# A change to a kernel

A Trainium2 kernel in raw Bass. Each change is traced through the code before it is run; then its result is given, and at the end why.

## The inputs

The reference program's inputs, by name, type and shape:

~~~text
x: float32 [32, 128, 2048]
cond_128: float32 [32, 128]
fside_S_0: float32 [128]
L0_cond_weight: float32 [128, 32, 9]
L0_cond_c_weight: float32 [128, 128]
L1_cond_W0: float32 [128, 128]
L1_cond_b0: float32 [128]
L1_cond_W1: float32 [128, 128]
L1_cond_b1: float32 [128]
L1_cond_W2: float32 [128, 8]
L1_cond_b2: float32 [8]
L1_cond_weight: float32 [8, 128, 128, 1]
L1_cond_bias_k: float32 [8, 128]
L2_cond_W0: float32 [128, 128]
L2_cond_b0: float32 [128]
L2_cond_W1: float32 [128, 128]
L2_cond_b1: float32 [128]
L2_cond_W2: float32 [128, 8]
L2_cond_b2: float32 [8]
L2_cond_weight: float32 [8, 128, 128, 1]
L2_cond_bias_k: float32 [8, 128]
L3_cond_weight: float32 [128, 32, 9]
L3_cond_c_weight: float32 [128, 128]
~~~

## The kernel

This version passes the check below. Parts that the changes do not touch are left out, as marked.

~~~python
from contextlib import ExitStack
import concourse.bass as bass
from concourse import mybir
F32 = mybir.dt.float32
F32R = mybir.dt.float32r
ALU = mybir.AluOpType
ACT = mybir.ActivationFunctionType
AX = mybir.AxisListType
N, C, L = 32, 128, 2048
G = 4
GC = C // G
TAPS, PAD = 9, 4
PH = C // GC
S = L // PH
SHIFTS = TAPS + PH - 1
TURNS = 3 * SHIFTS
K = 8
D = 128
DMA = 16
RELAY = G * DMA
ATT = 2 * K
BIAS = 2 * G + 1
def conditioned_residual_kernel(nc, x, cond, side, conv0_w, ctx0_w, mix1, mix2, conv3_w, ctx3_w, out):
    ctx = ExitStack()
    with ctx:
        def sb(name, shape, dt=F32):
            return ctx.enter_context(nc.sbuf_tensor(name, shape, dt))
        def sem(name):
            return ctx.enter_context(nc.semaphore(name))
        x_in = [sb(f"x_in{i}", [C, L]) for i in range(2)]
        x_planes = sb("x_planes", [C, PH, S])
        x_hi = [sb(f"x_hi{i}", [C, PH, S + 2], F32R) for i in range(2)]
        x_lo = [sb(f"x_lo{i}", [C, PH, S + 2], F32R) for i in range(2)]
        y_hi = sb("y_hi", [C, G, S], F32R)
        y_lo = sb("y_lo", [C, G, S], F32R)
        z_hi = sb("z_hi", [C, PH, S + 2], F32R)
        z_lo = sb("z_lo", [C, PH, S + 2], F32R)
        out_taps = sb("out_taps", [C, G, S])
        out_planes = sb("out_planes", [C, PH, S])
        out_sb = [sb(f"out_sb{i}", [C, L]) for i in range(2)]
        taps_hi = [sb(f"taps_hi{l}", [C, SHIFTS, C], F32R) for l in range(2)]
        taps_lo = [sb(f"taps_lo{l}", [C, SHIFTS, C], F32R) for l in range(2)]
        mix1_w = sb("mix1_w", [C, K, C])
        mix2_wT = sb("mix2_wT", [C, K, C])
        mat1 = sb("mat1", [C, C])
        mat2T = sb("mat2T", [C, C])
        acc1 = sb("acc1", [C, C])
        acc2 = sb("acc2", [C, C])
        prod = sb("prod", [C, 2, C], F32R)
        mix_w = [sb(f"mix_w{i}", [C, G, 2, C], F32R) for i in range(2)]
        att_tab = sb("att_tab", [C, N, ATT])
        agg = sb("agg", [C, 2, N])
        bias_tab = sb("bias_tab", [C, N, BIAS])
        ident = sb("ident", [C, C])
        fold = sb("fold", [C, GC])
        ones = sb("ones", [GC, C])
        o0, o1 = out_sb[0], out_sb[1]
        conv_in = [o0[:, 288 * l:288 * l + GC * TAPS].rearrange("o (c k) -> o c k", k=TAPS) for l in range(2)]
        side_groups = o0[0:G, 576:576 + GC]
        side_steps = o0[0:GC, 608:608 + G * N].rearrange("o (g n) -> o g n", g=G)
# ... lines 61 to 75 stand in the diff
        mix2_in = out_taps[:, 0:G // 2, :].rearrange("o g (k i) -> o (g k) i", i=C)
        soft = sb("soft", [N, 64])
        att_exp = [soft[:, K * l:K * l + K] for l in range(2)]
        att = [soft[:, 16 + K * l:16 + K * l + K] for l in range(2)]
        att_max = [soft[:, 32 + l:33 + l] for l in range(2)]
        att_sum = [soft[:, 34 + l:35 + l] for l in range(2)]
        att_inv = [soft[:, 36 + l:37 + l] for l in range(2)]
        attT_sb = sb("attT_sb", [K, 2, N])
        spread = sb("spread", [N, N, 2 * K])
        ps = ctx.enter_context(nc.psum_tensor("ps", [C, 8, 512], F32))
        conv_w_in = [sem(f"conv_w_in{l}") for l in range(2)]
        ctx_w_in = [sem(f"ctx_w_in{l}") for l in range(2)]
# ... lines 88 to 91 left out
        side_steps_done = sem("side_steps_done")
        hidden_w_in = [sem(f"hidden_w_in{m}") for m in range(2)]
        hidden_b_in = sem("hidden_b_in")
        key_w_in = sem("key_w_in")
        key_b_in = sem("key_b_in")
        bias_k_in = sem("bias_k_in")
        mix1_arrived = sem("mix1_arrived")
        mix2_arrived = sem("mix2_arrived")
        ident_step = sem("ident_step")
# ... lines 101 to 108 stand in the diff
        condT_done = sem("condT_done")
        ctxT_psum = sem("ctxT_psum")
        ctx_rep_done = sem("ctx_rep_done")
        gelu_tables = sem("gelu_tables")
        bias_psum = sem("bias_psum")
        bias_tab_done = sem("bias_tab_done")
        hidden_psum = sem("hidden_psum")
        hidden_done = sem("hidden_done")
        logits_psum = sem("logits_psum")
        max_done = sem("max_done")
        exp_done = sem("exp_done")
# ... lines 120 to 126 left out
        agg_done = sem("agg_done")
        mixed_psum = sem("mixed_psum")
        mixed_step = sem("mixed_step")
        mix2T_psum = sem("mix2T_psum")
        mix2T_done = sem("mix2T_done")
        halo_done = sem("halo_done")
# ... lines 133 to 135 left out
        x_loaded = [sem(f"x_loaded{i}") for i in range(2)]
        x_planed = sem("x_planed")
        x_hi_done = sem("x_hi_done")
        x_lo_done = sem("x_lo_done")
        conv0_done = sem("conv0_done")
        y_hi_done = sem("y_hi_done")
        y_lo_done = sem("y_lo_done")
        mats_step = sem("mats_step")
        prod_done = sem("prod_done")
        prod_hi_done = sem("prod_hi_done")
        prod_lo_done = sem("prod_lo_done")
        mix_w_spread = [sem(f"mix_w_spread{i}") for i in range(2)]
        mix_done = sem("mix_done")
        z_hi_done = sem("z_hi_done")
        z_lo_done = sem("z_lo_done")
# ... lines 151 to 159 left out
        def wait(eng, s, value):
            if not isinstance(value, int) or value > 0:
                eng.wait_ge(s, value)
        class Step:
            def __init__(self, half, parity):
                self.half, self.parity, self.i = half, parity, 2 * half + parity
            def has(self, d):
                return not isinstance(self.half, int) or 0 <= self.i + d < N
            def at(self, i):
                return isinstance(self.half, int) and self.i == i
            def par(self, d):
                return (self.parity + d) % 2
            def pair(self, d):
                return self.half + (self.parity + d) // 2
        LOOP = (1, (N - 4) // 2)
        ALL = [Step(i // 2, i % 2) for i in range(N + 1)]
# ... lines 176 to 191 stand in the diff
                b = t.i + d
                sp.wait_ge(x_planed, b - 1)
                sp.dma_start(x_in[t.par(d)][:, :], x[b]).then_inc(x_loaded[t.par(d)], DMA)
            def relay_out(t, d):
                b = t.i + d
                sp.wait_ge(out_act, 2 * (b + 1))
                sp.wait_ge(out_dve, 2 * (b + 1))
                wait(sp, out_woven, b)
                for g in range(G):
                    sp.dma_start(out_planes[rows(g), :, :], out_taps[:, g, :])\
                      .then_inc(out_relaid, DMA)
            def store(t, d):
                b = t.i + d
                sp.wait_ge(out_woven, b + 1)
                sp.dma_start(out[b], out_sb[t.par(d)][:, :]).then_inc(out_stored[t.par(d)], DMA)
            def spread_mix_w(t, d):
                b = t.i + d
                sp.wait_ge(prod_hi_done, b + 1)
                sp.wait_ge(prod_lo_done, b + 1)
                wait(sp, mix_done, PH * (b - 1))
                for p in range(PH):
                    sp.dma_start(mix_w[t.par(d)][rows(p), :, :, :].rearrange("o g h z -> o g (h z)").bitcast(F32),
                                 prod[:, :, :].rearrange("m h z -> m (h z)").bitcast(F32))\
                      .then_inc(mix_w_spread[t.par(d)], DMA)
            def one(t):
                if t.has(-2) and not t.at(N + 1):
                    relay_out(t, -2)
                if t.has(4):
                    load_x(t, 4)
                if t.has(-2) and not t.at(N + 1):
                    store(t, -2)
                if t.has(1):
                    spread_mix_w(t, 1)
            sp.dma_start(conv_in[0], conv0_w).then_inc(conv_w_in[0], DMA)
# ... lines 226 to 233 stand in the diff
            load_x(zero, 3)
            spread_mix_w(zero, 0)
            for t in ALL:
                one(t)
            b = N - 1
            for g in range(G):
                if g < 2:
                    sp.wait_ge(out_act, 2 * b + g + 1)
                else:
                    sp.wait_ge(out_dve, 2 * b + g - 1)
                if g == 0:
                    sp.wait_ge(out_woven, b)
                sp.dma_start(out_planes[rows(g), :, :], out_taps[:, g, :])\
                  .then_inc(last_relaid[g], DMA)
            for h in range(2):
                sp.wait_ge(last_woven[h], 1)
                sp.dma_start(out[b, :, h * L // 2:(h + 1) * L // 2], out_sb[b % 2][:, h * L // 2:(h + 1) * L // 2])\
                  .then_inc(out_stored[b % 2], DMA)
            sp.wait_ge(out_stored[0], DMA * (N // 2))
            sp.wait_ge(out_stored[1], DMA * (N // 2 + 1))
        @block.gpsimd
        def _(pool):
            def plane_x(t, d):
                b = t.i + d
                pool.wait_ge(x_loaded[t.par(d)], DMA * (t.pair(d) + t.par(d)))
                pool.wait_ge(x_lo_done, b)
                pool.wait_ge(x_hi_done, b)
                pool.tensor_copy(x_planes[:, :, :], x_in[t.par(d)][:, :].rearrange("c (s p) -> c p s", p=PH))\
                    .then_inc(x_planed, 1)
            def weave_out(t, d):
                b = t.i + d
                pool.wait_ge(out_relaid, RELAY * (b + 1))
                wait(pool, out_stored[t.par(d)], DMA * t.pair(d))
                pool.tensor_copy(out_sb[t.par(d)][:, :].rearrange("c (s p) -> c p s", p=PH), out_planes[:, :, :])\
                    .then_inc(out_woven, 1)
            def one(t):
                if t.has(2):
                    plane_x(t, 2)
                if t.has(-2) and not t.at(N + 1):
                    weave_out(t, -2)
            pool.memset(ident[:, :], 0.0).then_inc(ident_step, 1)
            pool.wait_ge(ident_step, 1)
# ... lines 276 to 301 stand in the diff
        @block.scalar
        def _(act):
            def high_x(t, d):
                b, p = t.i + d, t.par(d)
                act.wait_ge(x_planed, b + 1)
                wait(act, conv0_done, G * (b - 1))
                act.activation(x_hi[p][:, :, 1:S + 1], x_planes[:, :, :], ACT.Copy).then_inc(x_hi_done, 1)
            def high_y(t):
                b = t.i
                for g in range(G):
                    act.wait_ge(conv0_done, G * b + g + 1)
                    act.activation(y_hi[:, g, :], ps[:, bank(t, 0) + g, :], ACT.Identity,
                                   bias=bias_tab[:, b, g:g + 1]).then_inc(y_hi_done, 1)
            def high_z(t):
                b = t.i
                if t.at(0):
                    act.wait_ge(bias_tab_done, 3)
                for h in range(2):
                    act.wait_ge(mix_done, PH * b + 2 * h + 2)
                    k = bank(t, 0) + 2 * h
                    act.activation(z_hi[:, 2 * h:2 * h + 2, 1:S + 1], ps[:, k:k + 2, :], ACT.Identity,
                                   bias=bias_tab[:, b, 2 * G:BIAS]).then_inc(z_hi_done, 1)
            def evac_out(t, d):
                b = t.i + d
                wait(act, out_relaid, RELAY * b)
                for g in range(2):
                    act.wait_ge(conv3_done, G * b + g + 1)
                    act.activation(out_taps[:, g, :], ps[:, bank(t, d) + g, :], ACT.Identity,
                                   bias=bias_tab[:, b, G + g:G + g + 1]).then_inc(out_act, 1)
            def weave_last(h):
                s = slice(0, S // 2)
                act.activation(out_sb[1][:, 0:L // 2].rearrange("c (s p) -> c p s", p=PH), out_planes[:, :, s],
# ... lines 334 to 349 stand in the diff
                               ACT.Copy).then_inc(mix2T_done, 1)
# ... lines 351 to 403 stand in the diff
                act.wait_ge(last_relaid[g], DMA)
            act.wait_ge(out_stored[1], DMA * (N // 2 - 1))
            weave_last(0)
        @block.vector
        def _(dve):
            def low_x(t, d):
                b, p = t.i + d, t.par(d)
                dve.wait_ge(x_hi_done, b + 1)
                dve.tensor_tensor(out=x_lo[p][:, :, 1:S + 1], in0=x_planes[:, :, :],
                                  in1=x_hi[p][:, :, 1:S + 1].bitcast(F32), op=ALU.subtract).then_inc(x_lo_done, 1)
            def low_y(t):
                b = t.i
                for g in range(G):
                    dve.wait_ge(y_hi_done, G * b + g + 1)
                    dve.scalar_tensor_tensor(out=y_lo[:, g, :], in0=ps[:, bank(t, 0) + g, :],
                                             scalar=bias_tab[:, b, g:g + 1],
                                             in1=y_hi[:, g, :].bitcast(F32), op0=ALU.add, op1=ALU.subtract)\
                       .then_inc(y_lo_done, 1)
            def low_z(t):
                b = t.i
                for h in range(2):
                    dve.wait_ge(z_hi_done, 2 * b + h + 1)
                    k = bank(t, 0) + 2 * h
                    dve.scalar_tensor_tensor(out=z_lo[:, 2 * h:2 * h + 2, 1:S + 1], in0=ps[:, k:k + 2, :],
                                             scalar=bias_tab[:, b, 2 * G:BIAS],
                                             in1=z_hi[:, 2 * h:2 * h + 2, 1:S + 1].bitcast(F32),
                                             op0=ALU.add, op1=ALU.subtract).then_inc(z_lo_done, 1)
            def evac_out(t, d):
                b = t.i + d
                wait(dve, out_relaid, RELAY * b)
                for g in range(2, G):
                    dve.wait_ge(conv3_done, G * b + g + 1)
                    dve.tensor_scalar(out_taps[:, g, :], ps[:, bank(t, d) + g, :],
                                      bias_tab[:, b, G + g:G + g + 1], None, ALU.add).then_inc(out_dve, 1)
            def mix_matrices(t, d):
                b = t.i + d
                wait(dve, prod_done, b)
                for k in range(K):
                    for l, (w, mat, acc) in enumerate(((mix1_w, mat1, acc1), (mix2_wT, mat2T, acc2))):
                        src, dst = (acc, mat) if k % 2 else (mat, acc)
                        if k:
                            dve.wait_ge(mats_step, 2 * K * b + 2 * (k - 1) + l + 1)
                        inputs = [w[:, k, :], (src if k else ident)[:, :]]
                        o = dst[:, :]
                        if l == 0 and k == K - 1:
                            inputs = [a.rearrange("m (g o) -> m g o", g=G) for a in inputs]
                            o = o.rearrange("m (o g) -> m g o", g=G)
                        dve.scalar_tensor_tensor(out=o, in0=inputs[0], scalar=att_tab[:, b, K * l + k:K * l + k + 1],
                                                 in1=inputs[1], op0=ALU.mult, op1=ALU.add).then_inc(mats_step, 1)
            def split_product(t, d):
                b = t.i + d
                dve.wait_ge(prod_done, b + 1)
                wait(dve, mix_w_spread[t.par(d - 1)], RELAY * (t.pair(d - 1) + 1) if not (t.at(-d)) else 0)
                at = prod_at(t, d)
                dve.tensor_copy(prod[:, 0, :], at).then_inc(prod_hi_done, 1)
                dve.wait_ge(prod_hi_done, b + 1)
                dve.tensor_tensor(out=prod[:, 1, :], in0=at, in1=prod[:, 0, :].bitcast(F32), op=ALU.subtract)\
# ... lines 461 to 487 stand in the diff
                if t.has(2):
# ... lines 489 to 512 stand in the diff
                dve.wait_ge((x0_high, x_hi_done)[h], 1)
# ... lines 514 to 527 stand in the diff
                dve.wait_ge(att_step, 2 * l + 1)
                dve.tensor_scalar(att[l], att_exp[l], att_inv[l], None, ALU.mult).then_inc(att_step, 1)
            dve.wait_ge(att_step, 4)
            dve.tensor_tensor(out=spread[:, :, :],
# ... lines 532 to 547 stand in the diff
            mix_matrices(zero, 0)
# ... lines 549 to 559 stand in the diff
            dve.wait_ge(agg_done, 1)
            for l in range(2):
# ... lines 562 to 569 stand in the diff
            for g in range(G):
                dve.wait_ge(last_relaid[g], DMA)
            dve.wait_ge(out_stored[1], DMA * (N // 2 - 1))
            dve.tensor_copy(out_sb[1][:, L // 2:L].rearrange("c (s p) -> c p s", p=PH), out_planes[:, :, S // 2:S])\
               .then_inc(last_woven[1], 1)
        @block.tensor
# ... lines 576 to 583 stand in the diff
                        if n == TURNS - 1:
                            tile.then_inc(done, 1)
# ... lines 586 to 595 stand in the diff
                    pe.wait_ge(z_lo_done, 2 * (b + 1))
                conv_turns(bank(t, d), 1, z_hi, z_lo, conv3_done, turns)
            def product(t, d):
                b = t.i + d
                pe.wait_ge(mats_step, 2 * K * (b + 1))
                if not (t.at(-d) or t.at(1 - d)):
                    pe.wait_ge(y_lo_done, G * b)
                pe.matmul(prod_at(t, d), mat1[:, :], mat2T[:, :], start=True, stop=True).then_inc(prod_done, 1)
            def mix(t):
                b, w = t.i, mix_w[t.par(0)]
                pe.wait_ge(y_lo_done, G * (b + 1))
                pe.wait_ge(mix_w_spread[t.par(0)], RELAY * (t.half + 1))
                if t.has(1) and not t.at(0):
                    pe.wait_ge(prod_lo_done, b + 2)
                n = 0
                for g in range(G):
                    for h, a in ((0, y_hi), (0, y_lo), (1, y_hi)):
                        for p in range(PH):
                            tile = pe.matmul(ps[:, bank(t, 0) + p, :], w[rows(p), g, h, :], a[rows(p), g, :],
                                             start=(n == 0), stop=(n == 3 * G - 1))
                            if n == 3 * G - 1:
                                tile.then_inc(mix_done, 1)
# ... lines 618 to 624 stand in the diff
                if t.has(1) and not t.at(0):
                    product(t, 1)
                if t.has(-1):
# ... lines 628 to 644 stand in the diff
                    last = pe.transpose(ps[:, 4 + h, 128 * k:128 * k + 128], mix2_in[:, 4 * h + k, :], ident[:, :])
# ... lines 646 to 654 stand in the diff
                pe.wait_ge(repeat_done, 2)
                pe.wait_ge(side_steps_done, 1)
                for l in range(2):
                    pe.matmul(ps[:, 7, 256 + 128 * l:384 + 128 * l], repeat[l],
                              side_steps.rearrange("o g n -> o (g n)"), start=True, stop=False)
                    for g in range(G):
                        o = ps[:, 7, 256 + 128 * l + N * g:256 + 128 * l + N * g + N]
                        last = pe.matmul(o, ctx_rep[l][:, 128 * g:128 * g + 128], condT, start=False,
# ... lines 663 to 677 stand in the diff
                pe.wait_ge(key_w_in, 2 * DMA)
                pe.wait_ge(key_b_in, 2 * DMA)
                for l in range(2):
                    o = ps[0:N, 6, 192 + K * l:192 + K * l + K]
# ... lines 682 to 711 stand in the diff
            pe.wait_ge(attT_done, 1)
            pe.wait_ge(bias_k_in, 2 * DMA)
            for l in range(2):
# ... lines 715 to 727 stand in the diff
            for t in ALL[2 * LOOP[1]:]:
                one(t)
_INS = ['x', 'cond_128', 'fside_S_0', 'L0_cond_weight', 'L0_cond_c_weight',
# ... lines 731 to 752 left out
~~~

## The check

Each version is built for the chip and then run in the instruction-level simulator with its race detector on. The run must end, and the outputs must be finite and agree with the reference within bounds. A version can fail by a data race, a semaphore race, a deadlock, NaN or inf, wrong values, a read of memory that it has not written, or a refusal by the build. The simulator fills memory that was never written with NaN and refuses most reads of bytes that still belong to an earlier tile.

## Change 1, to the kernel above

~~~diff
--- before.py
+++ after.py
@@ -61,15 +61,16 @@
         repeat = [o0[0:GC, 736 + C * l:736 + C * l + C] for l in range(2)]
         mixed_terms = o0[:, 1024:1024 + N * K].rearrange("c (n k) -> c n k", k=K)
         mixed_sum = o0[:, 1280:1280 + N]
-        ctx_rep = [o1[:, 512 * l:512 * l + 512] for l in range(2)]
-        mlp_w = [[o1[:, 1024 + 256 * l + 128 * m:1152 + 256 * l + 128 * m] for m in range(2)] for l in range(2)]
-        mlp_b = [[o1[:, 1536 + 2 * l + m:1537 + 2 * l + m] for m in range(2)] for l in range(2)]
-        key_w = [o1[:, 1544 + K * l:1544 + K * l + K] for l in range(2)]
-        key_b = [o1[0:1, 1560 + K * l:1560 + K * l + K] for l in range(2)]
-        bias_k = [o1[0:K, 1576 + 128 * l:1704 + 128 * l] for l in range(2)]
-        hid = [[o1[:, 1832 + 32 * (2 * l + m):1864 + 32 * (2 * l + m)] for m in range(2)] for l in range(2)]
+        ctx_rep = [out_taps[:, 2 + l, :] for l in range(2)]
+        mlp_w = [[o1[:, 1152 + 256 * l + 128 * m:1280 + 256 * l + 128 * m] for m in range(2)] for l in range(2)]
+        mlp_b = [[o0[0:1, 1312 + 256 * l + 128 * m:1440 + 256 * l + 128 * m] for m in range(2)] for l in range(2)]
+        key_w = [o1[:, 1664 + K * l:1664 + K * l + K] for l in range(2)]
+        key_b = [o1[0:1, 1680 + K * l:1680 + K * l + K] for l in range(2)]
+        bias_k = [o1[0:K, 1696 + 128 * l:1824 + 128 * l] for l in range(2)]
+        hid = [[o0[:, 1824 + 32 * (2 * l + m):1856 + 32 * (2 * l + m)] for m in range(2)] for l in range(2)]
         op = out_planes[:, :, :].rearrange("c p s -> c (p s)")
-        blocks = op[:, 0:TAPS * C].rearrange("o (t m) -> o t m", t=TAPS)
+        blocks = [b[:, 0:TAPS * C].rearrange("o (t m) -> o t m", t=TAPS) for b in (op, o1)]
+        taps_raw = op[:, 1568:1568 + TAPS * GC].rearrange("c (t o) -> c t o", t=TAPS)
         ctx_in = [op[:, 1152 + 128 * l:1280 + 128 * l] for l in range(2)]
         condT = op[:, 1408:1408 + N]
         cond_in = op[0:N, 1440:1568]
@@ -101,8 +102,9 @@
         bias_tab_zeroed = sem("bias_tab_zeroed")
         fold_done = sem("fold_done")
         taps_zeroed = sem("taps_zeroed")
-        blocks_step = sem("blocks_step")
-        taps_psum = sem("taps_psum")
+        blocks_step = [sem(f"blocks_step{l}") for l in range(2)]
+        taps_psum = [sem(f"taps_psum{l}") for l in range(2)]
+        taps_raw_done = sem("taps_raw_done")
         taps_hi_done = [sem(f"taps_hi_done{l}") for l in range(2)]
         taps_lo_done = [sem(f"taps_lo_done{l}") for l in range(2)]
         condT_psum = sem("condT_psum")
@@ -176,16 +178,19 @@
         def bank(t, d):
             return G * t.par(d)
         def prod_at(t, d):
-            if t.at(-d) or t.at(1 - d):
+            if t.at(-d):
                 return ps[:, 6, 384:512]
+            if t.at(1 - d):
+                return ps[:, bank(t, d - 1), 0:C]
             return ps[:, bank(t, d - 1), 0:C]
+        def taps_at(l):
+            return ps[:, (4, 7)[l], 0:TAPS * GC].rearrange("c (t o) -> c t o", t=TAPS)
         def phase_columns(w, l, p):
             view = w[l][:, p:p + TAPS, :]
             return view[:, :, GC * p:GC * p + GC] if l == 0 else view[:, :, p:C:PH]
         def rows(r):
             return slice(GC * r, GC * r + GC)
-        def blocks_seen(l):
-            return (2 + G) if l == 0 else 2 * (2 + G) - 1
+        BLOCKS = 2 + G
         @block.sync
         def _(sp):
             def load_x(t, d):
@@ -226,8 +231,9 @@
             for h in range(2):
                 sp.dma_start(x_in[0][:, h * L // 2:(h + 1) * L // 2], x[0, :, h * L // 2:(h + 1) * L // 2])\
                   .then_inc(x0_halves[h], DMA)
+            sp.dma_start(conv_in[1], conv3_w).then_inc(conv_w_in[1], DMA)
+            sp.dma_start(x_in[1][:, :], x[1]).then_inc(x_loaded[1], DMA)
             sp.dma_start(mix2_in, mix2[6].rearrange("k o i -> o k i")).then_inc(mix2_arrived, DMA)
-            sp.dma_start(x_in[1][:, :], x[1]).then_inc(x_loaded[1], DMA)
             sp.dma_start(mix1_w[:, :, :], mix1[6].rearrange("k o i -> o k i")).then_inc(mix1_arrived, DMA)
             zero = Step(0, 0)
             load_x(zero, 2)
@@ -276,26 +282,35 @@
             pool.affine_select(out=ident[:, :], in_=ident[:, :], compare_op=ALU.not_equal, fill=1.0, base=0,
                                pattern=[[-1, C]], channel_multiplier=1).then_inc(ident_step, 1)
             pool.memset(ones[:, :], 1.0).then_inc(ident_step, 1)
-            for l, m in enumerate((mix1, mix2)):
-                pool.dma_start(mlp_b[l][0], m[1].rearrange("(c a) -> c a", a=1)).then_inc(hidden_b_in, DMA)
-                pool.dma_start(mlp_b[l][1], m[3].rearrange("(c a) -> c a", a=1)).then_inc(hidden_b_in, DMA)
-            for w in (taps_hi[0], taps_lo[0], taps_hi[1], taps_lo[1]):
-                pool.memset(w[:, 0:PH - 1, :].bitcast(F32), 0.0).then_inc(taps_zeroed, 1)
-                pool.memset(w[:, TAPS:SHIFTS, :].bitcast(F32), 0.0).then_inc(taps_zeroed, 1)
-            for buf in x_hi + x_lo + [z_hi, z_lo]:
-                pool.memset(buf[:, :, 0:S + 2:S + 1].bitcast(F32), 0.0).then_inc(halo_done, 1)
-            pool.memset(bias_tab[:, :, :], 0.0).then_inc(bias_tab_zeroed, 1)
+            pool.memset(fold[:, :], 0.0).then_inc(fold_done, 1)
+            for g in range(G):
+                pool.wait_ge(fold_done, g + 1)
+                pool.affine_select(out=fold[:, :], in_=fold[:, :], compare_op=ALU.not_equal, fill=1.0, base=-GC * g,
+                                   pattern=[[-1, GC]], channel_multiplier=1).then_inc(fold_done, 1)
+            for l in range(2):
+                for w in (taps_hi[l], taps_lo[l]):
+                    pool.memset(w[:, 0:PH - 1, :].bitcast(F32), 0.0).then_inc(taps_zeroed, 1)
+                    pool.memset(w[:, TAPS:SHIFTS, :].bitcast(F32), 0.0).then_inc(taps_zeroed, 1)
+                if l == 0:
+                    for buf in x_hi + x_lo + [z_hi, z_lo]:
+                        pool.memset(buf[:, :, 0:S + 2:S + 1].bitcast(F32), 0.0).then_inc(halo_done, 1)
+                    pool.memset(blocks[1], 0.0).then_inc(blocks_step[1], 1)
             pool.wait_ge(ident_step, 2)
             unit = ident[0:GC, 0:GC]
             pool.tensor_copy(repeat[0].rearrange("r (p o) -> r p o", p=PH),
                              unit.rearrange("r (a o) -> r a o", a=1).to_broadcast([GC, PH, GC])).then_inc(repeat_done, 1)
             pool.tensor_copy(repeat[1].rearrange("r (o p) -> r o p", p=PH),
                              unit.rearrange("r (o a) -> r o a", a=1).to_broadcast([GC, GC, PH])).then_inc(repeat_done, 1)
-            for l, m in enumerate((mix1, mix2)):
-                pool.dma_start(key_b[l], m[5].rearrange("(a k) -> a k", a=1)).then_inc(key_b_in, DMA)
+            pool.memset(bias_tab[:, :, :], 0.0).then_inc(bias_tab_zeroed, 1)
             for l, m in enumerate((mix1, mix2)):
                 pool.dma_start(bias_k[l], m[7]).then_inc(bias_k_in, DMA)
             plane_x(Step(0, 0), 1)
+            pool.wait_ge(taps_hi_done[1], PH)
+            pool.wait_ge(taps_raw_done, 1)
+            for p in range(PH):
+                pool.tensor_tensor(out=phase_columns(taps_lo, 1, p), in0=taps_raw,
+                                   in1=phase_columns(taps_hi, 1, p).bitcast(F32), op=ALU.subtract)\
+                    .then_inc(taps_lo_done[1], 1)
             for t in ALL:
                 one(t)
         HALOS = 6
@@ -334,16 +349,14 @@
                                ACT.Copy).then_inc(last_woven[h], 1)
             def taps_high(l, p):
                 act.wait_ge(taps_zeroed, 4 * (l + 1))
-                act.wait_ge(taps_psum, l + 1)
-                act.activation(phase_columns(taps_hi, l, p),
-                               ps[:, 4, 0:TAPS * GC].rearrange("c (t o) -> c t o", t=TAPS), ACT.Copy)\
+                act.wait_ge(taps_psum[l], 1)
+                act.activation(phase_columns(taps_hi, l, p), taps_at(l), ACT.Copy)\
                    .then_inc(taps_hi_done[l], 1)
             def gelus(m):
                 act.wait_ge(hidden_psum, m + 1)
-                act.wait_ge(hidden_b_in, 4 * DMA)
                 for l in range(2):
-                    act.activation(hid[l][m], ps[:, 6, 64 + 32 * (2 * m + l):96 + 32 * (2 * m + l)], ACT.Gelu,
-                                   bias=mlp_b[l][m]).then_inc(hidden_done, 1)
+                    act.activation(hid[l][m], ps[:, 6, 64 + 32 * (2 * m + l):96 + 32 * (2 * m + l)], ACT.Gelu)\
+                       .then_inc(hidden_done, 1)
             def mix2_transposed(h):
                 act.wait_ge(mix2T_psum, h + 1)
                 act.activation(mix2_wT[:, 4 * h:4 * h + 4, :].rearrange("i k o -> i (k o)"), ps[:, 4 + h, :],
@@ -351,53 +364,61 @@
             def one(t):
                 if t.has(0) and not t.at(0):
                     high_y(t)
-                if t.has(2):
+                if t.has(2) and not t.at(0):
                     high_x(t, 2)
                 if t.has(-1):
                     evac_out(t, -1)
                 if t.has(0):
                     high_z(t)
+                if t.at(0):
+                    high_x(t, 2)
             act.dma_start(cond_in, cond).then_inc(cond_arrived, DMA)
+            for l, m in enumerate((mix1, mix2)):
+                act.dma_start(mlp_w[l][0], m[0]).then_inc(hidden_w_in[0], DMA)
+            for l, m in enumerate((mix1, mix2)):
+                act.dma_start(mlp_b[l][0], m[1].rearrange("(a c) -> a c", a=1)).then_inc(hidden_w_in[0], DMA)
             act.wait_ge(ident_step, 3)
             act.activation(soft[0:1, 40:41], ones[0:1, 0:1], ACT.Gelu).then_inc(gelu_tables, 1)
-            act.dma_start(mlp_w[0][0], mix1[0]).then_inc(hidden_w_in[0], DMA)
-            act.dma_start(mlp_w[1][0], mix2[0]).then_inc(hidden_w_in[0], DMA)
-            act.dma_start(mlp_w[0][1], mix1[2]).then_inc(hidden_w_in[1], DMA)
-            act.dma_start(mlp_w[1][1], mix2[2]).then_inc(hidden_w_in[1], DMA)
-            act.dma_start(ctx_in[0], ctx0_w).then_inc(ctx_w_in[0], DMA)
-            act.dma_start(ctx_in[1], ctx3_w).then_inc(ctx_w_in[1], DMA)
+            for l, m in enumerate((mix1, mix2)):
+                act.dma_start(mlp_w[l][1], m[2]).then_inc(hidden_w_in[1], DMA)
+            for l, m in enumerate((mix1, mix2)):
+                act.dma_start(mlp_b[l][1], m[3].rearrange("(a c) -> a c", a=1)).then_inc(hidden_w_in[1], DMA)
             act.dma_start(side_groups, side.rearrange("(g o) -> g o", g=G)).then_inc(side_in, DMA)
+            for l, w in enumerate((ctx0_w, ctx3_w)):
+                act.dma_start(ctx_in[l], w).then_inc(ctx_w_in[l], DMA)
             for l, m in enumerate((mix1, mix2)):
                 act.dma_start(key_w[l], m[4]).then_inc(key_w_in, DMA)
-            act.dma_start(conv_in[1], conv3_w).then_inc(conv_w_in[1], DMA)
-            for p in range(PH):
-                taps_high(0, p)
-            gelus(0)
-            act.wait_ge(halo_done, HALOS)
-            for h in range(2):
+                act.dma_start(key_b[l], m[5].rearrange("(a k) -> a k", a=1)).then_inc(key_b_in, DMA)
+            def high_x0(h):
                 act.wait_ge((x0_planed, x_planed)[h], 1)
                 s = slice(h * S // 2, (h + 1) * S // 2)
                 act.activation(x_hi[0][:, :, 1 + s.start:1 + s.stop], x_planes[:, :, s], ACT.Copy)\
                    .then_inc((x0_high, x_hi_done)[h], 1)
+            gelus(0)
+            act.wait_ge(halo_done, HALOS)
+            high_x0(0)
+            for p in range(PH):
+                taps_high(0, p)
+            high_x0(1)
             gelus(1)
+            act.wait_ge(max_done, 2)
+            for l in range(2):
+                act.activation(att_exp[l], ps[0:N, 6, 192 + K * l:192 + K * l + K], ACT.Exp,
+                               bias=att_max[l], accum_out=att_sum[l]).then_inc(exp_done, 1)
             act.wait_ge(ctxT_psum, 2)
             for l in range(2):
                 rep = ctx_rep[l].rearrange(("d (g q o) -> d g q o", "d (g o q) -> d g q o")[l], g=G, q=PH)
                 for q in range(PH):
                     act.activation(rep[:, :, q, :], ps[:, 7, 128 * l:128 * l + 128].rearrange("d (g o) -> d g o", g=G),
                                    ACT.Copy).then_inc(ctx_rep_done, 1)
-            act.wait_ge(max_done, 2)
-            for l in range(2):
-                act.activation(att_exp[l], ps[0:N, 6, 192 + K * l:192 + K * l + K], ACT.Exp,
-                               bias=att_max[l], accum_out=att_sum[l]).then_inc(exp_done, 1)
-            act.wait_ge(bias_tab_done, 2)
-            zero = Step(0, 0)
-            high_y(zero)
             mix2_transposed(0)
             mix2_transposed(1)
+            zero = Step(0, 0)
             high_x(zero, 1)
             for p in range(PH):
                 taps_high(1, p)
+            act.activation(taps_raw, taps_at(1), ACT.Copy).then_inc(taps_raw_done, 1)
+            high_y(zero)
             for t in ALL:
                 one(t)
             for g in range(G):
@@ -461,27 +482,31 @@
                    .then_inc(prod_lo_done, 1)
             def tap_blocks(l):
                 dve.wait_ge(conv_w_in[l], DMA)
-                wait(dve, taps_psum, l)
+                dve.wait_ge(blocks_step[l], 1)
                 for g in range(G):
-                    dve.tensor_copy(blocks[rows(g), :, rows(g)], conv_in[l][rows(g), :, :].rearrange("o c t -> o t c"))\
-                       .then_inc(blocks_step, 1)
-                dve.wait_ge(blocks_step, blocks_seen(l) - 1)
-                dve.tensor_tensor(out=blocks[:, PAD, :], in0=blocks[:, PAD, :], in1=ident[:, :], op=ALU.add)\
-                   .then_inc(blocks_step, 1)
-            def taps_low(l, p):
-                dve.wait_ge(taps_hi_done[l], PH)
-                dve.tensor_tensor(out=phase_columns(taps_lo, l, p),
-                                  in0=ps[:, 4, 0:TAPS * GC].rearrange("c (t o) -> c t o", t=TAPS),
-                                  in1=phase_columns(taps_hi, l, p).bitcast(F32), op=ALU.subtract)\
-                   .then_inc(taps_lo_done[l], 1)
+                    dve.tensor_copy(blocks[l][rows(g), :, rows(g)],
+                                    conv_in[l][rows(g), :, :].rearrange("o c t -> o t c")).then_inc(blocks_step[l], 1)
+                dve.wait_ge(ident_step, 2)
+                dve.wait_ge(blocks_step[l], BLOCKS - 1)
+                dve.tensor_tensor(out=blocks[l][:, PAD, :], in0=blocks[l][:, PAD, :], in1=ident[:, :], op=ALU.add)\
+                   .then_inc(blocks_step[l], 1)
+            def taps_low(p):
+                dve.wait_ge(taps_hi_done[0], PH)
+                dve.tensor_tensor(out=phase_columns(taps_lo, 0, p), in0=taps_at(0),
+                                  in1=phase_columns(taps_hi, 0, p).bitcast(F32), op=ALU.subtract)\
+                   .then_inc(taps_lo_done[0], 1)
             def bias_table(l):
                 dve.tensor_copy(bias_tab[:, :, G * l:G * l + G],
                                 ps[:, 7, 256 + 128 * l:384 + 128 * l].rearrange("c (g n) -> c n g", g=G))\
                    .then_inc(bias_tab_done, 1)
             def one(t):
+                if t.at(0):
+                    low_y(t)
                 if t.has(1):
                     mix_matrices(t, 1)
-                if not t.at(0) and t.has(0):
+                if t.at(0):
+                    low_z(t)
+                elif t.has(0):
                     low_y(t)
                 if t.has(1):
                     split_product(t, 1)
@@ -489,24 +514,20 @@
                     low_x(t, 2)
                 if t.has(-1):
                     evac_out(t, -1)
-                if t.has(0):
+                if t.has(0) and not t.at(0):
                     low_z(t)
             zero = Step(0, 0)
-            dve.memset(blocks, 0.0).then_inc(blocks_step, 1)
-            dve.wait_ge(ident_step, 2)
-            for g in range(G):
-                dve.tensor_copy(fold[rows(g), :], ident[rows(g), rows(g)]).then_inc(fold_done, 1)
-            dve.wait_ge(blocks_step, 1)
-            tap_blocks(0)
+            dve.memset(blocks[0], 0.0).then_inc(blocks_step[0], 1)
             dve.wait_ge(condT_psum, 1)
             dve.tensor_copy(condT, ps[:, 6, 0:N]).then_inc(condT_done, 1)
+            tap_blocks(0)
             for h in range(2):
                 dve.wait_ge(x0_halves[h], DMA)
                 dve.tensor_copy(x_planes[:, :, h * S // 2:(h + 1) * S // 2],
                                 x_in[0][:, h * L // 2:(h + 1) * L // 2].rearrange("c (s p) -> c p s", p=PH))\
                    .then_inc((x0_planed, x_planed)[h], 1)
             for p in range(PH):
-                taps_low(0, p)
+                taps_low(p)
             dve.wait_ge(halo_done, HALOS)
             dve.wait_ge(x_planed, 1)
             for h in range(2):
@@ -514,14 +535,15 @@
                 s = slice(h * S // 2, (h + 1) * S // 2)
                 half = dve.tensor_tensor(out=x_lo[0][:, :, 1 + s.start:1 + s.stop], in0=x_planes[:, :, s],
                                          in1=x_hi[0][:, :, 1 + s.start:1 + s.stop].bitcast(F32), op=ALU.subtract)
+                if h == 0:
+                    dve.wait_ge(logits_psum, 1)
+                    for l in range(2):
+                        dve.tensor_reduce(out=att_max[l], in_=ps[0:N, 6, 192 + K * l:192 + K * l + K], axis=AX.X,
+                                          op=ALU.max, negate=True).then_inc(max_done, 1)
             half.then_inc(x_lo_done, 1)
             dve.wait_ge(sideT_psum, 1)
             dve.tensor_copy(side_steps, ps[0:GC, 5, 0:G].rearrange("o (g a) -> o g a", a=1)
                             .to_broadcast([GC, G, N])).then_inc(side_steps_done, 1)
-            dve.wait_ge(logits_psum, 1)
-            for l in range(2):
-                dve.tensor_reduce(out=att_max[l], in_=ps[0:N, 6, 192 + K * l:192 + K * l + K], axis=AX.X, op=ALU.max,
-                                  negate=True).then_inc(max_done, 1)
             for l in range(2):
                 dve.wait_ge(exp_done, l + 1)
                 dve.reciprocal(att_inv[l], att_sum[l]).then_inc(att_step, 1)
@@ -532,16 +554,16 @@
                               in0=soft[:, 16:32].rearrange("n (a k) -> n a k", a=1).to_broadcast([N, N, 2 * K]),
                               in1=ident[0:N, 0:N].rearrange("n (m a) -> n m a", a=1).to_broadcast([N, N, 2 * K]),
                               op=ALU.mult).then_inc(spread_done, 1)
-            dve.wait_ge(bias_psum, 1)
-            dve.wait_ge(bias_tab_zeroed, 1)
-            bias_table(0)
-            bias_table(1)
             dve.wait_ge(attT_psum, 1)
             dve.tensor_copy(attT_sb[:, :, :], ps[0:K, 6, 256:320].rearrange("k (l n) -> k l n", l=2))\
                .then_inc(attT_done, 1)
             dve.wait_ge(att_tab_psum, 1)
             dve.tensor_copy(att_tab[:, :, :], ps[:, 5, :].rearrange("c (n k) -> c n k", n=N)).then_inc(att_tab_done, 1)
-            low_y(zero)
+            tap_blocks(1)
+            dve.wait_ge(bias_psum, 1)
+            dve.wait_ge(bias_tab_zeroed, 1)
+            bias_table(0)
+            bias_table(1)
             dve.wait_ge(att_tab_done, 1)
             dve.wait_ge(mix1_arrived, DMA)
             dve.wait_ge(mix2T_done, 2)
@@ -549,11 +571,8 @@
             dve.wait_ge(agg_psum, 1)
             dve.tensor_copy(agg[:, :, :], ps[:, 6, 320:384].rearrange("c (l n) -> c l n", l=2)).then_inc(agg_done, 1)
             split_product(zero, 0)
-            dve.wait_ge(x_planed, 2)
-            low_x(zero, 1)
-            tap_blocks(1)
             dve.wait_ge(mixed_psum, 1)
-            dve.tensor_tensor(out=mixed_terms, in0=ps[:, 7, 0:N * K].rearrange("c (k n) -> c n k", k=K),
+            dve.tensor_tensor(out=mixed_terms, in0=ps[:, 4, 0:N * K].rearrange("c (k n) -> c n k", k=K),
                               in1=att_tab[:, :, K:2 * K], op=ALU.mult).then_inc(mixed_step, 1)
             dve.wait_ge(mixed_step, 1)
             dve.tensor_reduce(out=mixed_sum, in_=mixed_terms, axis=AX.X, op=ALU.add).then_inc(mixed_step, 1)
@@ -562,8 +581,8 @@
                 dve.wait_ge(mixed_step, 2 + l)
                 dve.tensor_tensor(out=mixed_sum if l == 0 else bias_tab[:, 0:N, 2 * G], in0=mixed_sum,
                                   in1=agg[:, l, :], op=ALU.add).then_inc(mixed_step if l == 0 else bias_tab_done, 1)
-            for p in range(PH):
-                taps_low(1, p)
+            dve.wait_ge(x_planed, 2)
+            low_x(zero, 1)
             dve.wait_ge(bias_tab_done, 3)
             for t in ALL:
                 one(t)
@@ -576,8 +595,8 @@
         def _(pe):
             def conv_turns(first_bank, l, hi, lo, done, turns):
                 for n in turns:
-                    d, k = n // 3, n % 3
-                    w, a = ((taps_hi[l], hi), (taps_hi[l], lo), (taps_lo[l], hi))[k]
+                    k, d = n // SHIFTS, n % SHIFTS
+                    w, a = ((taps_hi[l], hi), (taps_lo[l], hi), (taps_hi[l], lo))[k]
                     for g in range(G):
                         tile = pe.matmul(ps[:, first_bank + g, :], w[rows(g), d, :],
                                          a[rows(g), d % PH, d // PH:d // PH + S], start=(n == 0), stop=(n == TURNS - 1))
@@ -586,10 +605,14 @@
             def conv0(t, turns=range(TURNS)):
                 b = t.i
                 if turns[0] == 0:
-                    pe.wait_ge(x_lo_done, b + 1)
+                    pe.wait_ge(x_hi_done, b + 1)
                     wait(pe, out_act, 2 * (b - 1))
                     wait(pe, out_dve, 2 * (b - 1))
-                conv_turns(bank(t, 0), 0, x_hi[t.par(0)], x_lo[t.par(0)], conv0_done, turns)
+                for low in (False, True):
+                    part = [n for n in turns if (n >= 2 * SHIFTS) == low]
+                    if low and part and part[0] == 2 * SHIFTS:
+                        pe.wait_ge(x_lo_done, b + 1)
+                    conv_turns(bank(t, 0), 0, x_hi[t.par(0)], x_lo[t.par(0)], conv0_done, part)
             def conv3(t, d, turns=range(TURNS)):
                 b = t.i + d
                 if turns[0] == 0:
@@ -618,7 +641,7 @@
                         n += 1
             MID = TURNS // 2
             def one(t):
-                if t.has(0) and not t.at(0):
+                if t.has(0) and not t.at(0) and not t.at(1):
                     conv0(t)
                 if t.has(-1):
                     conv3(t, -1, range(MID))
@@ -628,17 +651,12 @@
                     conv3(t, -1, range(MID, TURNS))
                 if t.has(0):
                     mix(t)
-                if t.at(0):
-                    product(t, 1)
-                    pe.wait_ge(prod_lo_done, 2)
-                    pe.wait_ge(taps_lo_done[1], PH)
-                    pe.wait_ge(bias_tab_done, 3)
             def tap_matmuls(l):
-                pe.wait_ge(blocks_step, blocks_seen(l))
-                pe.wait_ge(fold_done, G)
+                pe.wait_ge(blocks_step[l], BLOCKS)
+                pe.wait_ge(fold_done, 1 + G)
                 for k in range(TAPS):
-                    last = pe.matmul(ps[:, 4, GC * k:GC * k + GC], blocks[:, k, :], fold[:, :], start=True, stop=True)
-                last.then_inc(taps_psum, 1)
+                    last = pe.matmul(taps_at(l)[:, k, :], blocks[l][:, k, :], fold[:, :], start=True, stop=True)
+                last.then_inc(taps_psum[l], 1)
             def mix2_transposes(h):
                 pe.wait_ge(mix2_arrived, DMA)
                 for k in range(4):
@@ -646,9 +664,9 @@
                 last.then_inc(mix2T_psum, 1)
             def mixed_bias():
                 pe.wait_ge(agg_done, 1)
-                pe.wait_ge(bias_tab_done, 2)
+                pe.wait_ge(mix2T_done, 2)
                 for k in range(K):
-                    last = pe.matmul(ps[:, 7, N * k:N * k + N], mix2_wT[:, k, :], agg[:, 0, :], start=True, stop=True)
+                    last = pe.matmul(ps[:, 4, N * k:N * k + N], mix2_wT[:, k, :], agg[:, 0, :], start=True, stop=True)
                 last.then_inc(mixed_psum, 1)
             def conv_biases():
                 pe.wait_ge(ctx_rep_done, 2 * PH)
@@ -663,15 +681,15 @@
                                          stop=(g == G - 1))
                 last.then_inc(bias_psum, 1)
             def hidden(m):
-                pe.wait_ge(hidden_w_in[m], 2 * DMA)
+                pe.wait_ge(hidden_w_in[m], 4 * DMA)
                 if m == 0:
                     pe.wait_ge(condT_done, 1)
                 else:
                     pe.wait_ge(hidden_done, 2)
                 for l in range(2):
-                    at = 64 + 32 * (2 * m + l)
-                    last = pe.matmul(ps[:, 6, at:at + 32], mlp_w[l][m], condT if m == 0 else hid[l][0],
-                                     start=True, stop=True)
+                    at = ps[:, 6, 64 + 32 * (2 * m + l):96 + 32 * (2 * m + l)]
+                    pe.matmul(at, mlp_b[l][m], ones[0:1, 0:N], start=True, stop=False)
+                    last = pe.matmul(at, mlp_w[l][m], condT if m == 0 else hid[l][0], start=False, stop=True)
                 last.then_inc(hidden_psum, 1)
             def logits():
                 pe.wait_ge(hidden_done, 4)
@@ -682,30 +700,31 @@
                     pe.matmul(o, hid[l][1], key_w[l], start=True, stop=False)
                     last = pe.matmul(o, ones[0:1, 0:N], key_b[l], start=False, stop=True)
                 last.then_inc(logits_psum, 1)
-            zero = Step(0, 0)
+            zero, first = Step(0, 0), Step(0, 1)
             pe.wait_ge(ident_step, 3)
             pe.wait_ge(cond_arrived, DMA)
             pe.transpose(ps[:, 6, 0:N], cond_in, ident[0:N, 0:N]).then_inc(condT_psum, 1)
+            hidden(0)
             tap_matmuls(0)
-            hidden(0)
+            hidden(1)
             pe.wait_ge(side_in, DMA)
             pe.transpose(ps[0:GC, 5, 0:G], side_groups, ident[0:G, 0:G]).then_inc(sideT_psum, 1)
             for l in range(2):
                 pe.wait_ge(ctx_w_in[l], DMA)
                 pe.transpose(ps[:, 7, 128 * l:128 * l + 128], ctx_in[l], ident[:, :]).then_inc(ctxT_psum, 1)
-            hidden(1)
             logits()
-            pe.wait_ge(taps_lo_done[0], PH)
-            conv0(zero, range(MID))
-            conv_biases()
+            conv0(zero, range(SHIFTS))
             pe.wait_ge(att_step, 4)
             for l in range(2):
                 last = pe.transpose(ps[0:K, 6, 256 + N * l:256 + N * l + N], att[l], ident[0:N, 0:N])
             last.then_inc(attT_psum, 1)
             pe.wait_ge(spread_done, 1)
+            pe.wait_ge(side_steps_done, 1)
             pe.matmul(ps[:, 5, :], ones[0:N, :], spread[:, :, :].rearrange("n m k -> n (m k)"), start=True, stop=True)\
               .then_inc(att_tab_psum, 1)
-            conv0(zero, range(MID, TURNS))
+            conv_biases()
+            pe.wait_ge(taps_lo_done[0], PH)
+            conv0(zero, range(SHIFTS, 2 * SHIFTS))
             mix2_transposes(0)
             pe.wait_ge(att_tab_done, 1)
             mix2_transposes(1)
@@ -715,13 +734,23 @@
                 last = pe.matmul(ps[:, 6, 320 + N * l:320 + N * l + N], bias_k[l], attT_sb[:, l, :], start=True,
                                  stop=True)
             last.then_inc(agg_psum, 1)
-            pe.wait_ge(mix2T_done, 2)
-            pe.wait_ge(agg_done, 1)
+            pe.wait_ge(bias_tab_done, 2)
+            tap_matmuls(1)
+            conv0(zero, range(2 * SHIFTS, TURNS - 4))
+            mixed_bias()
             product(zero, 0)
-            mixed_bias()
-            tap_matmuls(1)
-            for t in ALL[:2 * LOOP[0]]:
-                one(t)
+            conv0(zero, range(TURNS - 4, TURNS))
+            pe.wait_ge(taps_hi_done[1], PH)
+            pe.wait_ge(taps_raw_done, 1)
+            pe.wait_ge(prod_lo_done, 1)
+            pe.wait_ge(mixed_step, 1)
+            conv0(first, range(2 * SHIFTS))
+            mix(zero)
+            conv0(first, range(2 * SHIFTS, TURNS))
+            product(zero, 1)
+            pe.wait_ge(prod_lo_done, 2)
+            pe.wait_ge(taps_lo_done[1], PH)
+            one(first)
             with pe.Fori(LOOP[0], LOOP[1]) as half:
                 one(Step(half, 0))
                 one(Step(half, 1))
~~~

### Trace

1. Hunks in order.
- Layout: `ctx_rep` moves to `out_taps[:, 2+l]`; `mlp_b` becomes one row in `o0` at 1312..1824; `hid` in `o0` at 1824..1952; `mlp_w`, `key_w`, `key_b`, `bias_k` in `o1` at 1152..1952; `blocks[0]` is `op[0:1152]`, `blocks[1]` is `o1[0:1152]`; new `taps_raw` in `op[1568:1856]`.
- `blocks_step` and `taps_psum` become per layer; new `taps_raw_done`.
- `prod_at` for b=1 moves to `ps[:, 0, 0:128]`; `taps_at` is bank 4 (l=0) or bank 7 (l=1).
- SP loads `conv_in[1]`; order of loads changed.
- Pool builds `fold`, zeroes `blocks[1]`, computes `taps_lo[1]`.
- ACT: GELU without bias, DMAs and prologue reordered, writes `taps_raw`; `act.wait_ge(bias_tab_done, 2)` removed.
- DVE: prologue reordered, `low_y`/`low_z` of step 0 move into `one`; `mixed_terms` reads bank 4.
- PE: turn order k-major; biases by matmul; `mixed_bias` into bank 4; prologue rewritten, `conv0(first)` pulled forward.

2. Counts. `fold_done`: memset plus 4 selects gives 5 = `1 + G`, each select waiting for the one before. `blocks_step[l]`: 1 + 4 + 1 = 6 = `BLOCKS`, the add waits for 5. `hidden_w_in[m]`: four DMAs, waited at the full `4 * DMA`. `taps_zeroed`: 4 after l=0, 8 after l=1, matching `4 * (l + 1)`. All agree.

3. Layout. `o0`: `mixed_sum` ends at 1312, `mlp_b` ends at 1312+256+128+128 = 1824, `hid` ends at 1856+96 = 1952. `o1`: `mlp_w` ends at 1664, `key_w` at 1680, `key_b` at 1696, `bias_k` at 1952. `op`: `cond_in` ends at 1568, `taps_raw` at 1856. `mix2_in` holds groups 0 and 1 of `out_taps`, `ctx_rep` groups 2 and 3. No overlap. `relay_out` first overwrites `out_planes` after conv3 of item 0, which follows `pe.wait_ge(taps_lo_done[1], PH)`, so Pool's read of `taps_raw` is finished by then.

4. Operands. Pool's new subtract reads `taps_raw` and `taps_hi`, both SBUF, so the GpSimd ban on PSUM is respected. It writes an `F32R` view from GpSimd; the Trainium skill does not say whether the build accepts that for a compute instruction, so it stays an open risk. The bias matmul has K=1: `mlp_b` is [1,128], `ones[0:1, 0:N]` is [1,32], giving [128,32]. Each l runs start, then accumulate, before the next start in bank 6, so no open group loses its bits. `conv0(zero)` in banks 0..3 stays open across other matmuls, which use banks 4..7 only.

5. Does `high_y(zero)` read `bias_tab` unordered now that its wait is gone? It waits `conv0_done >= g+1`. PE runs `pe.wait_ge(bias_tab_done, 2)` before the final turns that increment `conv0_done`. It also follows `taps_high(1, p)`, gated by `taps_psum[1]`, after the same wait. Ordered through PE.

6. Halos. `conv0(zero, range(SHIFTS))` waits `x_hi_done >= 1`, from `high_x0(1)`, after `act.wait_ge(halo_done, HALOS)`. `high_x0(0)` increments `x0_high`; ACT's queue is strict FIFO (the Trainium skill, PSUM page). `taps_hi[0]` is complete: PE's `logits` waits `hidden_done >= 4` from `gelus(1)`, which follows the four `taps_high(0, p)` on ACT.

7. Bank 6, DVE `condT` copy against PE. `hidden(0)` waits `condT_done`. `hidden(1)` waits `hidden_done >= 2`; `logits` waits 4. The max reduce waits `logits_psum`, the exp waits `max_done >= 2`, the `attT` transposes wait `att_step >= 4`, which follows the exps. `agg` matmuls wait `attT_done`. Closed so far.

8. Bank 6, `product(zero, 0)` writes `ps[:, 6, 384:512]`; DVE reads `ps[:, 6, 320:384]` for `agg`. The removed `pe.wait_ge(agg_done, 1)` survives inside `mixed_bias()`, which now precedes `product`. Closed.

9. Bank 4, first use. Tap matmuls write it, ACT `taps_high(0)` and DVE `taps_low` read it (DVE after `taps_hi_done[0] >= PH`). `mix2_transposes(0)` follows `pe.wait_ge(taps_lo_done[0], PH)`. `mixed_bias` waits `mix2T_done >= 2`. `conv0(first)` into banks 4..7 waits `mixed_step >= 1` (bank 4), `att_tab_done` and `mix2T_done` earlier (bank 5), `prod_lo_done >= 1` (bank 6), `taps_hi_done[1]` and `taps_raw_done` (bank 7). Each reader is covered.

10. Bank 5. The `att_tab` matmul now waits `side_steps_done`, ordering it after DVE's read of `ps[0:GC, 5, 0:G]`.

11. Bank 7. `conv_biases` waits `ctx_rep_done >= 2*PH`, so ACT has left it. `tap_matmuls(1)` follows `bias_tab_done >= 2`. Its readers are now both ACT. Closed.

12. Deadlock among prologues? ACT reaches `high_x(zero, 1)` after `mix2_transposed(1)`; it needs `x_planed >= 2` from Pool, which needs `x_lo_done >= 1` and `x_hi_done >= 1`; both come early. `x_loaded[1] >= DMA*(0+1)` is met. DVE: `low_x` half 0, then `logits_psum` (PE needs `gelus(1)`, which needs `high_x0(1)` from `x_planed >= 1`, already given). `tap_blocks(1)` precedes `bias_table`, so `blocks_step[1] = 6` before PE asks. PE order `mixed_bias`, `product` against DVE order `mix_matrices`, `agg`, `split_product`, `mixed_psum`: each need is upstream. `conv0(first)` waits `x_hi_done >= 2`, given. No cycle.

13. Step 0. `mix(zero)` needs `y_lo_done >= 4`: DVE passes `low_x(zero, 1)`, `bias_tab_done >= 3`, then `low_y`. `mix_matrices(t, 1)` needs `prod_done >= 1`. `low_z(0)` needs `mix(zero)` and `high_z`. `product(zero, 1)` writes bank 0 columns 0..127 after `conv0(first, range(24, 36))`. Are the readers of the mix result in bank 0 finished? Readers: ACT `high_z` h=0 and DVE `low_z` h=0 read `ps[:, 0:2, :]`.

14. Waits before that product: `mats_step >= 2*K*2 = 32`; the `y_lo_done` wait is skipped as `t.at(1 - d)` = `at(0)` holds; `x_lo_done >= 2` in the low part of `conv0(first)`. On DVE `mix_matrices(t, 1)` raises `mats_step` to 32 before `low_z(t)` is issued, and `x_lo_done = 2` comes from `low_x(zero, 1)`, earlier still. `z_lo_done` is waited only in `conv3`, inside `one(first)`, after the product. The printed `product` body is complete and the call list has nothing between `conv0(first, ...)` and `product(zero, 1)`.

15. So PE's write to `ps[:, 0, 0:128]` has no order against `high_z` and `low_z` reading the same bytes. Only the 48 matmuls of the low turns separate them in time. The old target, bank 6, held no live data. For b >= 2 the write falls where `conv3` has waited on z and accumulates; lines 618 to 645 are partly left out and that case is not judged here.

16. Remaining: `split_product(zero, 1)` follows `low_z` on DVE; `pe.wait_ge(prod_lo_done, 2)` orders conv3 of item 0 after it. ACT's `high_x(zero, 2)` waits `conv0_done >= 4` and `x_planed >= 3`; Pool's `plane_x` waits `x_lo_done >= 2`. No further fault.

17. Weighing. The missing edge in step 15 exists on every schedule; wrong z values would follow only on some timings. A build refusal of Pool's `F32R` output would come earlier but is only possible. The forecast is a data race on PSUM bank 0 between `product(zero, 1)` and the z evacuation of item 0.

Verdict before the run: it fails with a data race (chance of passing: 7 in 100).

### Result

The version failed with a data race.

~~~text
PsumBankConflict: PSUM bank conflict (core 0): PE WRITE(ps) and the earlier Activation READ(ps) both use PSUM bank 0, partitions 0-31, and nothing orders them: the earlier instruction is Activation instruction #50 and engine PE is only synchronized with Activation instructions through #49.
Prior Instruction I-985 : ACT Activation wait:S[mix_done]>=2 out=[dt.float32r@z_hi_set+1:[[2056, 128], [514, 2], [1, 512]]] in=[dt.float32@ps_set:[[4096, 128], [1, 1024]], dt.float32@bias_tab_set+8:[[288, 128], [1, 1]], 1, 0] func=ActivationFunctionType.Identity  update:S[z_hi_done]++1
Current Instruction I-3903 :  PE Matmult wait:S[mats_step]>=32 out=[dt.float32@ps_set:[[4096, 128], [1, 128]]] in=[dt.float32@mat2T_set:[[128, 128], [1, 128]], dt.float32@mat1_set:[[128, 128], [1, 128]]] start_tensor_calc=True stop_tensor_calc=True tile_size=(128, 128) tile_position=(0, 0)  update:S[prod_done]++1
~~~

## Trying a fix

Step 15 found it: I-3903, waiting only `mats_step>=32`, writes bank 0 unordered after Activation #50, I-985, `high_z` half 0. PE must wait `z_lo_done >= 2`, which covers both evacuations. Bank 6 is no alternative, because `conv0(first)` now accumulates there.

~~~diff
--- before.py
+++ after.py
@@ -748,4 +748,5 @@
             mix(zero)
             conv0(first, range(2 * SHIFTS, TURNS))
+            pe.wait_ge(z_lo_done, 2)
             product(zero, 1)
             pe.wait_ge(prod_lo_done, 2)
~~~

Both `low_z` halves follow their `z_hi_done` counts, so the second `z_lo_done` orders PE behind all readers of bank 0. No cycle appears: `low_z` precedes `split_product` on DVE and needs only `mix(zero)`, already issued. Later, `prod_lo_done >= 2` protects the product from `conv3`. The remaining risk is a fault in the steady steps or the values that this stop hid; passing is the likelier outcome. Chance of passing: 83 in 100.

The patched version passed the check.

The run confirms that the one wait closes the reported conflict and that the first stop hid no second fault from this check; the patched version was not run on a chip. It cures the fault and keeps the whole change. It also orders the product after the second half of z, which is read from banks 2 and 3; by the code, count 1 would cover bank 0 (not run). The forecast's "needs only `mix(zero)`" is false: `low_z` also waits for `z_hi_done`, and `high_z` for `bias_tab_done`.

## Why change 1 failed

The rule that decides is in the message and in the Trainium skill, page PSUM — Partial Sum Buffer: two engines in one bank and quadrant need a semaphore between them. In the passing kernel the skip under `t.at(1 - d)` was safe because this product went to `ps[:, 6, 384:512]`, which no z read of item 0 touches. Restoring the skipped wait would not help: for `b = 1` it is `y_lo_done >= 4`, which `mix(zero)` has already waited for. Here the product follows `mix(zero)`, so the last readers of bank 0 are those of z.

A chip would be harmed on some timings (not run). That page says such a collision raises an error and gives readers wrong data, and an early product overwrites 128 columns of unread z. In the Vector engine's program order `low_z` comes right after the increment to `mats_step` 32, and it still waits for `z_hi_done`.

The trace in hindsight. Steps 13 to 15 decided it.

Step 1 says that `low_y` and `low_z` of step 0 move into `one`. Only `low_y` does: the old `one` already called `low_z` for step 0, and the change moves that call earlier within `one`.

Step 15 has one false remark: "For b >= 2 the write falls where `conv3` has waited on z and accumulates". In `one(first)` the product for b = 2 goes to `bank(t, 0)` = 4, while `conv3(t, -1)` fills banks 0 to 3. The printed `pe.wait_ge(y_lo_done, G * b)` guards it. Lines 618 to 645 are all printed, most of them in the diff, so setting the case aside was unnecessary.

The doubt of steps 4 and 17 is settled for the build: it accepted Pool's `F32R` output, which the patched version keeps.

To carry over. When a change moves a matmul's PSUM output to another bank, list the earlier accesses of other engines to that bank and quadrant, and check that waits, directly or through a chain, order the matmul after them. Look closely at a branch that skips a wait or issues the matmul at another place than the usual one, since the usual wait may then name the wrong readers.
